# A change to a kernel

A Trainium2 kernel in raw Bass. Each change is traced through the code before it is run; then its result is given, and at the end why.

## The inputs

From the reference program:

~~~python
kernel_name = 'mk_gnn_resnorm_d2_gnn_r8_cd8d7b'
~~~

The reference program's inputs, by name, type and shape:

~~~text
x: float32 [1250, 1024]
src: int32 [40000]
dst: int32 [40000]
edge_type_2: int32 [40000]
L0_gnn_ln_weight: float32 [1024]
L0_gnn_W_rel: float32 [2, 1024, 286]
L0_gnn_W_root: float32 [1024, 286]
L0_gnn_conv_bias: float32 [286]
L0_gnn_wo_weight: float32 [286, 1024]
L1_gnn_ln_in_g: float32 [1024]
L1_gnn_ln_in_b: float32 [1024]
L1_gnn_W1: float32 [1024, 512]
L1_gnn_b1: float32 [512]
L1_gnn_W2: float32 [512, 256]
L1_gnn_b2: float32 [256]
L1_gnn_layer_Wa: float32 [3, 256, 256]
L1_gnn_layer_ba: float32 [3, 256]
L1_gnn_layer_Wb: float32 [3, 256, 256]
L1_gnn_layer_bb: float32 [3, 256]
L1_gnn_layer_ng: float32 [3, 256]
L1_gnn_layer_nb: float32 [3, 256]
L1_gnn_Wd1: float32 [256, 512]
L1_gnn_bd1: float32 [512]
L1_gnn_Wd2: float32 [512, 1024]
L1_gnn_bd2: float32 [1024]
L1_gnn_out_g: float32 [1024]
L1_gnn_out_b: float32 [1024]
~~~

## The kernel

This version passes the check below. Parts that the changes do not touch are left out, as marked.

~~~python
from contextlib import ExitStack
import concourse.bass as bass
from concourse import mybir
ALU = mybir.AluOpType
ACT = mybir.ActivationFunctionType
AX = mybir.AxisListType
F32 = mybir.dt.float32
F32R = mybir.dt.float32r
F16 = mybir.dt.float16
BF16 = mybir.dt.bfloat16
I32 = mybir.dt.int32
N, D, E = 1250, 1024, 40000
P = 125
T = N // P
PM = P // 16 * 16
KD = D // 128
R, F = 2, 286
FW = 3 * F
FH = FW // 2
FA = F // 2
YH = 2 * F + 4
FB = [128, 128, F - 256]
J = 4
H = 2
JH = J // H
LOW = 128
G = E // (P * J)
GP = G + 4
W = 11
NW = -(-N // W)
C = T * W
ND = N + 24
H1, HB, L = 512, 256, 3
K1, K2 = H1 // 128, HB // 128
SPAN = 16
ROUND = 1.5 * 2 ** 18
UG = KD + 1
PIECES = ((0, 1), (1, 2), (2, 4), (4, 6), (6, 8))
C0, CS = 374, 300
CH = [(0, 250), (250, 500), (750, 500)]
LAG = 3
EPS0, EPS = 1e-6, 1e-5
def graph_kernel(nc, x, src, dst, typ, ln_w, w_rel, w_root, conv_b, wo, g_in, b_in, w1, b1, w2, b2,
                 wa, ba, wb, bb, ng, nb, wd1, bd1, wd2, bd2, g_out, b_out, out):
    with ExitStack() as ctx:
        top = [16512]
        def at(off, name, shape, dt):
            return nc.alloc_sbuf_tensor_at(name, shape, dt, offset=off)
        def size(shape, dt):
            n = 2 if dt in (F16, BF16) else 4
            for k in shape[1:]:
                n *= k
            return -(-n // 32) * 32
        def stack(base, items):
            got = []
            for name, shape, dt in items:
                got.append(at(base, name, shape, dt))
                base += size(shape, dt)
            return got, base
# ... lines 60 to 85 left out
        (x1_rest, x1_first, wo_s, cb_b, ybuf, yT, tails, mv, small2, st2, b2_b, g_c, b_c, b1_c, ba_c, bd1_c), end2 = stack(root_base, [
# ... lines 87 to 89 left out
            ("b2_b", [P, HB], F32), ("g_c", [128, KD], F32), ("b_c", [128, KD], F32),
            ("b1_c", [128, K1], F32), ("ba_c", [128, K2], F32), ("bd1_c", [128, K1], F32)])
        def x_of(v):
            return (xt, xn)[v]
        def x1(t):
            return x1_first[:, t] if t < 6 else x1_rest[:, t - 6] if t < 9 else xt[:]
        adj1 = top[0] + size([P, T, ND], F32)
        adj1_end = top[0] + size([P, R, T, ND], F32)
        (w1_s, w2_s, xh, hT_m, r1T), end3 = stack(adj1, [
            ("w1_s", [128, KD, H1], F32), ("w2_s", [128, K1, HB], F32), ("xh", [128, 2, D], F32),
            ("hT_m", [128, 2, 4, 32 * KD], F32), ("r1T", [128, K1, 2 * P], F32)])
        (rT, wd1_s, wd2_s, nb_b, wb_s), end = stack(adj1, [
            ("rT", [128, K2, N], F32), ("wd1_s", [128, K2, H1], F32), ("wd2_s", [128, K1, D], F32),
            ("nb_b", [P, L, HB], F32), ("wb_s", [128, K2, HB], F32)])
        z_base = max(end, end3)
        (zT,), end = stack(z_base, [("zT", [128, K2, N], F32)])
        assert end <= adj1_end, (end, adj1_end)
        (xb,), end = stack(z_base, [("xb", [128, 2, 4, 32 * KD], F32)])
        assert end <= adj1_end
        adj_x = at(top[0], "adj_x", [P, R, T, ND], F32)
        (dT, h3T, x_bo, s5, ot), end5 = stack(top[0], [
            ("dT", [128, K1, 2 * P], F32), ("h3T", [128, K2, 2 * P], F32), ("x_bo", [P, 2, D], F32),
            ("s5", [P, 2, D], F32), ("ot", [P, 2, D], F32)])
        assert end5 <= adj1
# ... lines 114 to 122 left out
        assert end <= root_base
        (w5, junk), end = stack(y_base + size([P, T, HB], F32) + size([128, K2, HB], F32) + size([128, K1, 2 * P], F32), [
            ("w5", [P, 2, D], F32), ("junk", [P, D], F32)])
        assert end <= end4
        (dT_odd,), end = stack(y_base + size([P, T, HB], F32) + size([128, K2, HB], F32), [("dT_odd", [128, K1, 2 * P], F32)])
        assert end <= end4
        assert max(end1, end2) <= nc.sbuf_usable_end, (end1, end2, nc.sbuf_usable_end)
        wo_base = root_base + size([P, 9, D], F32)
        (bd2_b, go_b, bo_b, bb_b, ng_b), end5b = stack(wo_base, [
            ("bd2_b", [P, D], F32), ("go_b", [P, D], F32), ("bo_b", [P, D], F32),
            ("bb_b", [P, L, HB], F32), ("ng_b", [P, L, HB], F32)])
        assert end5b <= wo_base + size([P, 3, D], F32) + size([P, F], F32) + size([P, 5, F], F32)
        pb = ctx.enter_context(nc.psum_tensor("banks", [128, 8, 512], F32))
        def sem(name):
            return ctx.enter_context(nc.semaphore(name))
        def tiled(a):
            return a.rearrange("(t p) d -> t p d", p=P)
        def column(a):
            return a.rearrange("(k p) -> p k", p=128)
        def spread(a):
            return a.rearrange("(o d) -> o d", o=1).broadcast_to([P, a.shape[0]])
        x_t, out_t = tiled(x), tiled(out)
# ... lines 145 to 152 left out
        cb_in = sem("cb_in")
        wo_in, w2_in, wab_in, wd_in, rows_in, fin_in = (sem("wo_in"), sem("w2_in"), sem("wab_in"),
                                                        sem("wd_in"), sem("rows_in"), sem("fin_in"))
        w1_in = [sem(f"w1_in{f}") for f in range(K1)]
        iotas, adj_zero, small_set = sem("iotas"), sem("adj_zero"), sem("small_set")
        adj_rest = sem("adj_rest")
# ... lines 159 to 168 left out
        agg_mm, root_b, cnt_max, cnt_rcp, rel0_added, pre_elu, neg_part, elu_parts, elu_done = (
            sem(n) for n in ("agg_mm", "root_b", "cnt_max", "cnt_rcp", "rel0_added", "pre_elu",
                             "neg_part", "elu_parts", "elu_done"))
        adj_sum, adj_self, yT_ps, yT_copied, wo_mm, res_done, res_stats, res_mv = (
            sem(n) for n in ("adj_sum", "adj_self", "yT_ps", "yT_copied", "wo_mm", "res_done",
                             "res_stats", "res_mv"))
        ln1_sd, ln1_rstd, ln1_shift, x1_ready, x1_stats, x1_mv, ln2_sd, ln2_rstd, ln2_shift = (
            sem(n) for n in ("ln1_sd", "ln1_rstd", "ln1_shift", "x1_ready", "x1_stats", "x1_mv",
                             "ln2_sd", "ln2_rstd", "ln2_shift"))
        xh_ready, xhT_ps, hT_lo, hT_hi, r1_mm, r1_done, h_mm, h_done = (
            sem(n) for n in ("xh_ready", "xhT_ps", "hT_lo", "hT_hi", "r1_mm", "r1_done", "h_mm",
                             "h_done"))
        z_mm, z_lo, z_hi, wa_mm, r_lo, r_hi, wb_mm, z_b, z_stats, z_mv, z_sd, z_rstd = (
# ... lines 182 to 189 left out
                             "o_sq", "o_mv", "o_sd", "o_rstd"))
        o_gain, o_res, f_sq, f_mv, f_sd, f_rstd, f_shift, f_done, xo_done = (
            sem(n) for n in ("o_gain", "o_res", "f_sq", "f_mv", "f_sd", "f_rstd", "f_shift", "f_done",
                             "xo_done"))
        tails_set = sem("tails_set")
        half_done, out_half = sem("half_done"), sem("out_half")
        pad_in, xb_turned, xb_moved, hT_set = sem("pad_in"), sem("xb_turned"), sem("xb_moved"), sem("hT_set")
        def moved_to(c):
            return hT_m if c % 2 else hT_z
        out_done = [sem(f"out_done{u}") for u in range(2)]
        def window(b, q):
            return pb[0:P, b, q * R * C:(q + 1) * R * C].rearrange("p (r b w) -> p r b w", r=R, w=W)
        def wait_apart(eng, s, value):
            eng.wait_ge(s, 1)
            eng.wait_ge(s, value)
        block = ctx.enter_context(nc.Block())
        row_parts = (slice(0, PM), slice(PM, P))
        def load_w(eng, q):
            ks = slice(*PIECES[q])
            part = slice(ks.start * 128, ks.stop * 128)
            eng.dma_start(w_all[:, ks, 0:F], w_root[part].rearrange("(k p) f -> p k f", p=128)).then_inc(w_in[q], 16)
            for r in range(R):
                eng.dma_start(w_all[:, ks, (r + 1) * F:(r + 2) * F],
                              w_rel[r, part].rearrange("(k p) f -> p k f", p=128)).then_inc(w_in[q], 16)
        def r1_of(c, f):
            n = 128 if c else P
            return pb[:, 4 + f % 2, 0:2 * n].rearrange("p (u n) -> p u n", u=2)[:, :, 0:P]
        def zeros(n):
            return zero[:, 0:1].rearrange("p (a b) -> p a b", a=1).broadcast_to([P, T, n])
        @block.sync
        def _(sp):
            def load_x(t, v):
                for rows in row_parts:
                    sp.dma_start(x_of(v)[rows], x_t[t][rows]).then_inc(xs_in[v], 16)
            sp.dma_start(lnw8[:], ln_w.rearrange("(k p) -> k p", p=128)).then_inc(lnw_in, 16)
            load_x(0, 0)
            load_w(sp, 0)
            for a, d, done in ((dst_i, dst, dst_in), (src_i, src, src_in), (typ_i, typ, typ_in)):
                sp.dma_start(a[:], d.rearrange("(g e) -> g e", g=G)).then_inc(done, 16)
            for q in range(1, len(PIECES)):
                load_w(sp, q)
            load_x(1, 1)
            for u in range(2):
                sp.dma_start(xh[P:128, u], x_t[0][0:128 - P]).then_inc(pad_in, 16)
            with sp.Fori(0, T // 2 - 1) as i:
                for v in range(2):
                    sp.wait_ge(xnT_ps, i * 4 + 2 * v + 2)
                    sp.wait_ge(xn_sq, i * 2 + v + 1)
                    for rows in row_parts:
                        sp.dma_start(x_of(v)[rows], x_t[bass.ds(i * 2 + v + 2, 1), rows].rearrange("o p d -> (o p) d")).then_inc(xs_in[v], 16)
            sp.wait_ge(xnT_ps, 2 * T - 2)
            sp.wait_ge(xn_sq, T - 1)
            for rows in row_parts:
                sp.dma_start(xt[rows], x_t[0][rows]).then_inc(x_in, 16)
            sp.wait_ge(adj_done, 1)
            sp.wait_ge(proj_mm, 1 + 2 * T)
            sp.dma_start(cb_b[:], spread(conv_b)).then_inc(cb_in, 16)
            sp.dma_start(wo_s[:, 0:2, :], wo[0:256].rearrange("(k p) d -> p k d", p=128)).then_inc(wo_in, 16)
            for q in range(2):
                sp.dma_start(wo_s[32 * q:32 * q + FB[2], 2, q * 512:(q + 1) * 512],
                             wo[256:F, q * 512:(q + 1) * 512]).then_inc(wo_in, 16)
            vectors = ((g_c, g_in), (b_c, b_in), (b1_c, b1), (bd1_c, bd1))
            def next_x(t):
                sp.wait_ge(res_done, t)
                for rows in row_parts:
                    sp.dma_start(xt[rows], x_t[t][rows]).then_inc(x_in, 16)
            for t in range(1, T - 1):
                next_x(t)
                if t <= len(vectors):
                    a, d = vectors[t - 1]
                    with nc.allow_non_contiguous_dma(reason="vectors onto the partitions, 4 bytes each"):
                        sp.dma_start(a[:], column(d)).then_inc(consts_in, 16)
            sp.dma_start(b2_b[:], spread(b2)).then_inc(consts_in, 16)
            sp.wait_ge(agg_mm, T)
            sp.wait_ge(adj_sum, T)
            for f in range(K1):
                cols = slice(f * 128, (f + 1) * 128)
                sp.dma_start(w1_s[:, :, cols], w1[:, cols].rearrange("(k p) f -> p k f", p=128)).then_inc(w1_in[f], 16)
                if f == 1:
                    next_x(T - 1)
            sp.dma_start(w2_s[:], w2.rearrange("(k p) f -> p k f", p=128)).then_inc(w2_in, 16)
            def weights_of(i):
                sp.dma_start(wb_s[:], wb[i].rearrange("(k p) f -> p k f", p=128)).then_inc(wab_in, 16)
                with nc.allow_non_contiguous_dma(reason="a vector onto the partitions, 4 bytes each"):
                    sp.dma_start(ba_c[:], column(ba[i])).then_inc(wab_in, 16)
            def spread_rows(a, d):
                sp.dma_start(a[:], d.rearrange("l d -> (l d)").rearrange("(o d) -> o d", o=1)
                             .broadcast_to([P, L * HB]).rearrange("p (l d) -> p l d", l=L)).then_inc(rows_in, 16)
            sp.wait_ge(rel0_added, T)
            sp.dma_start(wa_s[:], wa[0].rearrange("(k p) f -> p k f", p=128)).then_inc(wab_in, 16)
            sp.wait_ge(wo_mm, 1 + 2 * T)
            for a, d in ((bd2_b, bd2), (go_b, g_out), (bo_b, b_out)):
                sp.dma_start(a[:], spread(d)).then_inc(fin_in, 16)
            spread_rows(bb_b, bb)
            spread_rows(ng_b, ng)
            def move(c):
                sp.wait_ge(xb_turned, 2 * c)
                if c >= 3:
                    sp.wait_ge(r1_mm, 1 + (c - 1) * K1)
                for g in range(4):
                    for q in range(4):
                        sp.dma_start(moved_to(c)[g * 32:(g + 1) * 32, :, q],
                                     xb[q * 32:(q + 1) * 32, :, g]).then_inc(xb_moved, 16)
            for c in range(1, T // 2):
                move(c)
            sp.wait_ge(h_mm, 1 + T)
            weights_of(0)
            spread_rows(nb_b, nb)
            sp.dma_start(wd1_s[:], wd1.rearrange("(k p) f -> p k f", p=128)).then_inc(wd_in, 16)
            sp.dma_start(wd2_s[:], wd2.rearrange("(k p) f -> p k f", p=128)).then_inc(wd_in, 16)
            for i in range(1, L):
                sp.wait_ge(wb_mm, T * i)
                sp.dma_start(wa_s[:], wa[i].rearrange("(k p) f -> p k f", p=128)).then_inc(wab_in, 16)
                weights_of(i)
            for t in range(T - 1):
                sp.wait_ge(f_done, t + 1)
                for rows in row_parts:
                    sp.dma_start(out_t[t][rows], ot[rows, t % 2]).then_inc(out_done[t % 2], 16)
            sp.wait_ge(f_done, T)
            for rows in row_parts:
                sp.dma_start(out_t[T - 1][rows, 512:D], ot[rows, (T - 1) % 2, 512:D]).then_inc(out_done[(T - 1) % 2], 16)
            for u in range(2):
                sp.wait_ge(out_done[u], 32 * T // 2)
            sp.wait_ge(out_half, 32)
        @block.gpsimd
        def _(pool):
            pool.iota(iota_r[:], [[1, 128]], base=0, channel_multiplier=0,
                      allow_small_or_imprecise_dtypes=True).then_inc(iotas, 1)
            pool.iota(iota_i[:], [[0, 1]], base=0, channel_multiplier=1,
                      allow_small_or_imprecise_dtypes=True).then_inc(iotas, 1)
            pool.wait_ge(small_set, 4)
            pool.iota(iota_c[:], [[16, R], [1, T], [32, W], [0, JH]], base=0, channel_multiplier=0,
                      allow_small_or_imprecise_dtypes=True).then_inc(iotas, 1)
            for c0 in (0, YH - 2):
                pool.tensor_scalar(y_hi[:, :, c0:c0 + 2], zero[:, 0:1].rearrange("p (a b) -> p a b", a=1).broadcast_to([P, T, 2]),
                                   1.0, None, ALU.add).then_inc(ones_set, 1)
            def second_norm(t):
                pool.wait_ge(ln2_shift, t + 1)
                if 2 <= t < 4:
                    pool.wait_ge(xhT_ps, 2 * t - 2)
                if t >= 4:
                    pool.wait_ge(xb_turned, t - 3)
                pool.tensor_scalar(xh[0:P, t % 2], x1(t), small2[:, 2, t:t + 1], small2[:, 3, t:t + 1],
                                   ALU.mult, ALU.add).then_inc(xh_ready, 1)
            def low_part(t, made):
                pool.wait_ge(hi_done, made)
                pool.tensor_tensor(h_lo[:, t], h[:, t], h_hi[:, t], ALU.subtract).then_inc(lo_done, 1)
            def with_bd2(t):
                pool.wait_ge(xh_ready, t + 1)
                pool.tensor_tensor(x1(t), x1(t), bd2_b[:], ALU.add).then_inc(xb_done, 1)
            pool.wait_ge(adj_sum, T)
            for t in range(4):
                second_norm(t)
            pool.wait_ge(fin_in, 48)
            pool.tensor_tensor(bo_b[:], bo_b[:], bd2_b[:], ALU.subtract).then_inc(bo_less, 1)
            for c in range(T // 2):
                for t in (2 * c + 4, 2 * c + 5):
                    if t < T:
                        second_norm(t)
                for t in (2 * c, 2 * c + 1):
                    low_part(t, t + 1)
                for t in (2 * c, 2 * c + 1):
                    with_bd2(t)
            with pool.Fori(1, L) as i:
                for t in range(T):
                    low_part(t, i * T + t + 1)
            pool.wait_ge(z_mm, L * len(CH))
            pool.wait_ge(bo_less, 1)
            pool.wait_ge(xb_done, T)
            for t in range(T):
                if t >= 2:
                    pool.wait_ge(o_res, t - 1)
                pool.tensor_tensor(x_bo[:, t % 2], x1(t), bo_b[:], ALU.add).then_inc(xo_done, 1)
        @block.scalar
        def _(act):
            for s in (xnT_copied, y_copied, hT_lo, r1_done, d1_done):
                act.sem_inc(s, 1)
            def filled(r, cols, n):
                return act.activation(adj[:, r, :, cols], zeros(n), ACT.Copy)
            def squares(t, v):
                act.wait_ge(xs_in[v], 32)
                act.activation(junk1[:], x_of(v)[:], ACT.Square, accum_out=small1[:, v:v + 1]).then_inc(xn_sq, 1)
            def root_of(t, v):
                act.wait_ge(xn_sq, t + 1)
                act.activation(small1[:, 2 + v:3 + v], small1[:, v:v + 1], ACT.Sqrt, bias=eps0[:, 0:1],
                               scale=1.0 / D).then_inc(xn_sd, 1)
            def weigh(q):
                for i in range(4):
                    k = 4 * q + i
                    ins = act.activation(xnT[:, k], pb[:, 6 + q, i * P:(i + 1) * P], ACT.Copy,
                                         scale=lnw[:, k:k + 1])
                ins.then_inc(xnT_copied, 1)
            def evacuate(t, v):
                wait_apart(act, proj_mm, 1 + t * 2 + 2)
                act.wait_ge(xn_rstd, t + 1)
                root, hi = y_root[:, bass.ds(t, 1)], y_hi[:, bass.ds(t, 1)]
                root, hi = root.rearrange("p o f -> p (o f)"), hi.rearrange("p o f -> p (o f)")
                rstd = small1[:, 4 + v:5 + v]
                act.activation(root, pb[0:P, 2 + 2 * v, 0:F], ACT.Copy, scale=rstd)
                act.activation(hi[:, 2:2 + FA], pb[0:P, 2 + 2 * v, F:FH], ACT.Copy, scale=rstd)
                act.activation(hi[:, 2 + FA:2 + 2 * F], pb[0:P, 3 + 2 * v, 0:FH], ACT.Copy, scale=rstd).then_inc(y_copied, 1)
            def tile_of_1(t, v, uses, last, cleared=None):
                act.wait_ge(xnT_ps, t * 2 + 2)
                act.wait_ge(proj_mm, 1 + t * 2)
                weigh(1)
                if not last:
                    act.wait_ge(xs_in[1 - v], uses)
                    act.activation(junk1[:], x_of(1 - v)[:], ACT.Square,
                                   accum_out=small1[:, 1 - v:2 - v]).then_inc(xn_sq, 1)
                    act.wait_ge(xn_rstd, t)
                    root_of(t + 1, 1 - v)
                    act.wait_ge(xnT_ps, t * 2 + 3)
                    act.wait_ge(proj_mm, 1 + t * 2 + 1)
                    weigh(0)
                if cleared is not None:
                    filled(1 - v, bass.ds(cleared, CS), CS).then_inc(adj_rest, 1)
                evacuate(t, v)
            act.wait_ge(small_set, 1)
            act.activation(small1[:, 6:7], eps0[:, 0:1], ACT.Sqrt)
            act.wait_ge(small_set, 3)
            filled(0, slice(0, C0), C0).then_inc(adj_zero, 1)
            act.wait_ge(lnw_ps, 1)
            act.copy(lnw[:], pb[:, 4, 480:480 + KD]).then_inc(lnw_set, 1)
            act.wait_ge(lnw_set, 1)
            act.wait_ge(xnT_ps, 1)
            weigh(0)
            act.wait_ge(xnT_ps, 2)
            weigh(1)
            squares(0, 0)
            root_of(0, 0)
            act.wait_ge(xnT_ps, 3)
            act.wait_ge(proj_mm, 1 + 1)
            weigh(0)
            act.wait_ge(codes_ready, 1)
            act.copy(farC[:, 0:G], pb[0:P, 1, 0:J * G].rearrange("p (j g) -> p g j", j=J)).then_inc(far_copied, 1)
            squares(1, 1)
            root_of(1, 1)
            evacuate(0, 0)
            with act.Fori(0, T // 2 - 2) as i:
                tile_of_1(i * 2 + 1, 1, i * 32 + 64, False, i * CS + C0)
                tile_of_1(i * 2 + 2, 0, i * 32 + 64, False, i * CS + C0)
            for t in (T - 3, T - 2):
                tile_of_1(t, t % 2, 32 * ((t + 1) // 2) + 32, False)
            tile_of_1(T - 1, 1, None, True)
            def elu_parts_of(t):
                act.wait_ge(neg_part, t + 1)
                act.activation(ybuf[:, 2], ybuf[:, 1], ACT.Exp)
                act.activation(ybuf[:, 3], ybuf[:, 0], ACT.Relu).then_inc(elu_parts, 1)
            def turned(t):
                act.wait_ge(yT_ps, t + 1)
                act.wait_ge(wo_mm, 1 + 2 * t)
                act.copy(yT[:, 0:2].rearrange("p k n -> p (k n)"), pb[:, 4, 0:2 * P])
                act.copy(yT[0:64, 2], pb[0:64, 4, 2 * P:3 * P]).then_inc(yT_copied, 1)
            def first_sd(t):
                act.wait_ge(res_mv, t + 1)
                act.activation(small2[:, 0, t:t + 1], mv[:, t, 1:2], ACT.Sqrt, bias=epsc[:, 0:1]).then_inc(ln1_sd, 1)
            def first_norm(t):
                act.wait_ge(ln1_shift, t + 1)
                act.activation(x1(t), x1(t), ACT.Identity, scale=small2[:, 0, t:t + 1],
                               bias=small2[:, 1, t:t + 1]).then_inc(x1_ready, 1)
            def second_sd(t):
                act.wait_ge(x1_mv, t + 1)
                act.activation(small2[:, 2, t:t + 1], mv[:, t, 3:4], ACT.Sqrt, bias=epsc[:, 0:1]).then_inc(ln2_sd, 1)
            def weigh_first(c):
                act.wait_ge(r1_mm, 1 + c * K1)
                act.wait_ge(xhT_ps, c * 4 + 1)
                for i in range(4):
                    ins = act.activation(hT[:, i, 0:P], pb[:, 0, i * P:(i + 1) * P], ACT.Identity,
                                         scale=g_c[:, i:i + 1], bias=b_c[:, i:i + 1])
                ins.then_inc(hT_lo, 1)
            def weigh_moved(t):
                c, u = t // 2, t % 2
                act.wait_ge(xb_moved, 256 * c)
                for k in range(KD):
                    part = moved_to(c)[:, u, :, k * 32:(k + 1) * 32]
                    ins = act.activation(part, part, ACT.Identity, scale=g_c[:, k:k + 1], bias=b_c[:, k:k + 1])
                ins.then_inc(hT_set, 1)
            def relus_of_3(c, blocks):
                for f in blocks:
                    if f == 0:
                        act.wait_ge(h_mm, 1 + c * 2)
                    act.wait_ge(r1_mm, 1 + c * K1 + f + 1)
                    act.activation(r1T[:, f].rearrange("p (u n) -> p u n", u=2), r1_of(c, f),
                                   ACT.Relu, bias=b1_c[:, f:f + 1]).then_inc(r1_done, 1)
# ... lines 474 to 500 left out
            def high_part(t, made):
                act.wait_ge(h_done, 1 + made)
                act.copy(h_hi[:, t], h[:, t]).then_inc(hi_done, 1)
# ... lines 504 to 515 left out
            def z_copies(i):
                for c, (c0, n) in enumerate(CH):
                    act.wait_ge(z_mm, i * 3 + c + 1)
                    act.copy(zT[:, 0, c0:c0 + n], pb[:, c, 0:n]).then_inc(z_lo, 1)
            def relus_of_a(i, c):
                c0, n = CH[c]
                for f in range(K2 if c == 2 else 1):
                    act.wait_ge(wa_mm, i * 6 + 2 * c + f + 1)
                    act.activation(rT[:, f, c0:c0 + n], pb[:, 3 * f + c, 0:n], ACT.Relu,
                                   bias=ba_c[:, f:f + 1]).then_inc(r_lo, 1)
            def z_deviation(i, t):
                act.wait_ge(z_mv, i * T + t + 1)
                act.activation(small4[:, 2 + t % 2:3 + t % 2], mv4[:, t % 2, 1:2], ACT.Sqrt,
                               bias=epsc[:, 0:1]).then_inc(z_sd, 1)
# ... lines 530 to 541 left out
            def copies(c):
                act.wait_ge(h3T_ps, c + 1)
                act.wait_ge(d1_mm, 1 + c * K1)
                act.copy(h3T[:].rearrange("p k (u n) -> p u k n", u=2),
                         pb[:, 0 if c < 2 else 6, 0:4 * P].rearrange("p (u k n) -> p u k n", u=2, k=K2)).then_inc(h3T_done, 1)
            def relus(c, blocks):
                for f in blocks:
                    if f == 0 and c > 1:
                        act.wait_ge(d2_mm, 1 + 2 * (c - 1))
                    act.wait_ge(d1_mm, 1 + c * K1 + f + 1)
                    act.activation((dT, dT_odd)[c % 2][:, f], pb[:, f % 2, 0:2 * P], ACT.Relu,
                                   bias=bd1_c[:, f:f + 1]).then_inc(d1_done, 1)
            def deviation(t, m, mean, squares, done):
                u = t % 2
                act.wait_ge(mean, t + 1)
                act.activation(junk[:], s5[:, u], ACT.Square, bias=mv5[:, u, m + 1:m + 2],
                               accum_out=sd5[:, u, m + 1:m + 2]).then_inc(squares, 1)
                act.wait_ge(squares, t + 1)
                act.activation(sd5[:, u, m:m + 1], sd5[:, u, m + 1:m + 2], ACT.Sqrt, bias=epsc[:, 0:1],
                               scale=1.0 / D).then_inc(done, 1)
            def o_deviation(t):
                deviation(t, 0, o_mv, o_sq, o_sd)
            def f_deviation(t):
                deviation(t, 2, f_mv, f_sq, f_sd)
            def last_norm(t):
                act.wait_ge(f_shift, t + 1)
                if t >= 2:
                    act.wait_ge(out_done[t % 2], 32 * (t // 2))
                act.activation(ot[:, t % 2], s5[:, t % 2], ACT.Identity, scale=rs5[:, t % 2, 1:2],
                               bias=rs5[:, t % 2, 2:3]).then_inc(f_done, 1)
# ... lines 572 to 620 left out
        def _(pe):
            for s in (proj_mm, wo_mm, r1_mm, h_mm, d1_mm, d2_mm,):
                pe.sem_inc(s, 1)
            def turn_edges(f, a):
                for j in range(J):
                    ins = pe.transpose(pb[0:P, f, j * G:(j + 1) * G], a[:, j * P:(j + 1) * P], ident[0:G, 0:G])
                return ins
            def count(b):
                for q in range(H):
                    for j in range(JH):
                        ins = pe.matmul(pb[:, b, q * R * C:(q + 1) * R * C], oh_low[:, b, q, :, j],
                                        oh_code[:, b, q, :, j], start=(j == 0), stop=(j == JH - 1))
                return ins
            def turn(q, v):
                for i in range(4):
                    k = 4 * q + i
                    ins = pe.transpose(pb[:, 6 + q, i * P:(i + 1) * P], x_of(v)[:, k * 128:(k + 1) * 128], ident[0:P, 0:P])
                ins.then_inc(xnT_ps, 1)
            def products(u, v):
                for n in range(2):
                    ins = pe.matmul(pb[0:P, 2 + 2 * v + n, 0:FH], xnT[:, u], w_all[:, u, n * FH:(n + 1) * FH],
                                    start=(u == 0), stop=(u == KD - 1))
                if u in (3, KD - 1):
                    ins.then_inc(proj_mm, 1)
            def tile_of_1(t, v, g0, odd, rows, uses):
                def row(r):
                    pe.wait_ge(onehots, g0 + r + 1)
                    pe.wait_ge(counts_free, g0 + r + 1)
                    count((odd + r) % 2).then_inc(counts_mm, 1)
# ... lines 650 to 665 left out
            def warm(n, bank):
                flat = oh_code[:, 0].rearrange("p q c j -> p (q c j)")
                for _i in range(n):
                    pe.matmul(pb[:, bank, 0:2 * R * C], flat[:, 0:128], flat[:, 0:2 * R * C], start=True, stop=True)
# ... lines 670 to 709 left out
            def turn_elu(t):
                pe.wait_ge(elu_done, t + 1)
                for i in range(2):
                    pe.transpose(pb[:, 4, i * P:(i + 1) * P], ybuf[:, 4, i * 128:(i + 1) * 128], ident[0:P, 0:P])
                pe.transpose(pb[0:64, 4, 2 * P:3 * P], tails[:], ident[0:P, 0:P]).then_inc(yT_ps, 1)
            def project(t):
# ... lines 716 to 722 left out
                for q in range(2):
                    rows = slice(32 * q, 32 * q + FB[2])
                    ins = pe.matmul(pb[0:P, 5 + q], yT[rows, 2], wo_s[rows, 2, q * 512:(q + 1) * 512],
                                    start=False, stop=True)
                    ins.then_inc(wo_mm, 1)
            def turn_chunk(c):
                for u in range(2):
                    pe.wait_ge(xh_ready, c * 2 + u + 1)
                    for q in range(2):
                        for i in range(4):
                            k = 4 * q + i
                            ins = pe.transpose(pb[:, 2 * u + q, i * P:(i + 1) * P],
                                               xh[0:P, u, k * 128:(k + 1) * 128], ident[0:P, 0:P])
                        ins.then_inc(xhT_ps, 1)
            def chunk_of_3(c, last):
# ... lines 738 to 740 left out
                else:
                    pe.wait_ge(hT_set, 2 * c)
                pe.wait_ge(r1_done, 1 + c * K1)
                for f in range(K1):
                    if f == 1:
                        pe.wait_ge(res_done, T)
                    if f >= 2:
                        pe.wait_ge(r1_done, 1 + c * K1 + f - 1)
                    pe.wait_ge(w1_in[f], 16)
                    for k in range(KD):
# ... lines 751 to 753 left out
                        else:
                            ins = pe.matmul(pb[:, 4 + f % 2, 0:256].rearrange("p (u q n) -> p u q n", u=2, q=4), w,
                                            moved_to(c)[:, :, :, k * 32:(k + 1) * 32], start=(k == 0), stop=(k == KD - 1))
                    ins.then_inc(r1_mm, 1)
                pe.wait_ge(r1_done, 1 + c * K1 + K1)
                pe.wait_ge(w2_in, 16)
                pe.wait_ge(h_done, 1 + c * 2)
                for u in range(2):
                    for k in range(K1):
                        ins = pe.matmul(pb[0:P, 6 + u, 0:HB], r1T[:, k, u * P:(u + 1) * P], w2_s[:, k],
                                        start=(k == 0), stop=(k == K1 - 1))
                    ins.then_inc(h_mm, 1)
            def relations(kind, a):
# ... lines 767 to 805 left out
            def passes(s):
                if s < T - 1:
                    return [(False, c, f, part) for f in range(K2) for part in (h_hi, h_lo)
                            for c in range(len(CH))]
                return [(True, c, f, part) for c in range(len(CH)) for f in range(K2)
                        for part in (h_hi, h_lo)]
# ... lines 812 to 827 left out
            def first(i, c):
                c0, n = CH[c]
                pe.wait_ge(z_lo, i * 3 + c + 1)
                pe.wait_ge(z_hi, i * 3 + c + 1)
                for f in range(K2):
                    for k in range(K2):
                        ins = pe.matmul(pb[:, 3 * f + c, 0:n], wa_s[:, k, f * 128:(f + 1) * 128],
                                        zT[:, k, c0:c0 + n], start=(k == 0), stop=(k == K2 - 1))
                    ins.then_inc(wa_mm, 1)
            def second(i, t):
                c = [c for c, (c0, n) in enumerate(CH) if c0 <= t * P < c0 + n][0]
                pe.wait_ge(r_lo, i * 4 + (1, 2, 4)[c])
                pe.wait_ge(r_hi, i * 2 + (1, 2, 2)[c])
                pe.wait_ge(z_b, 1 + i * T + max(t - 1, 0))
                for k in range(K2):
                    ins = pe.matmul(pb[0:P, 6 + t % 2, 0:HB], rT[:, k, t * P:(t + 1) * P], wb_s[:, k],
                                    start=(k == 0), stop=(k == K2 - 1))
                ins.then_inc(wb_mm, 1)
# ... lines 846 to 867 left out
            def turn_h(c):
# ... lines 869 to 872 left out
                elif c == 1:
                    pe.wait_ge(h3T_done, c)
                    pe.wait_ge(d1_done, 1 + (c - 1) * K1 + 3)
                elif c == 2:
                    pe.wait_ge(z_b, 1 + L * T)
# ... lines 878 to 884 left out
            def decode_1(c, f):
                if f == 0:
                    pe.wait_ge(h3T_done, c + 1)
                    pe.wait_ge(d1_done, 1 + c * K1)
                if f >= 2:
                    pe.wait_ge(d1_done, 1 + c * K1 + f - 1)
                for k in range(K2):
                    ins = pe.matmul(pb[:, f % 2, 0:2 * P], wd1_s[:, k, f * 128:(f + 1) * 128], h3T[:, k],
                                    start=(k == 0), stop=(k == K2 - 1))
                ins.then_inc(d1_mm, 1)
            def decode_2(c, u, q):
                if q == 0:
                    pe.wait_ge(d1_done, 1 + c * K1 + K1)
                    if c > 0:
                        pe.wait_ge(o_sum, 2 * (c - 1) + u + 1)
                for k in range(K1):
                    ins = pe.matmul(pb[0:P, 2 + 2 * u + q], (dT, dT_odd)[c % 2][:, k, u * P:(u + 1) * P],
                                    wd2_s[:, k, q * 512:(q + 1) * 512],
                                    start=(k == 0), stop=(k == K1 - 1))
                if q == 1:
                    ins.then_inc(d2_mm, 1)
# ... lines 906 to 916 left out
            pe.wait_ge(wd_in, 32)
            for f in range(K1):
                decode_1(0, f)
            second(i, 5)
# ... lines 921 to 949 left out
        def _(dve):
# ... lines 951 to 967 left out
            def step(ins):
                ins.then_inc(prep, 1)
                steps[0] += 1
                dve.wait_ge(prep, steps[0])
            def halves(a):
                return a[:].rearrange("g (q e) -> g q e", q=H)
# ... lines 974 to 996 left out
            def sift(ins):
                ins.then_inc(crowd, 1)
                crowds[0] += 1
                dve.wait_ge(crowd, crowds[0])
            NG = G * H
            NS = NG - SPAN
# ... lines 1003 to 1015 left out
            def spread_out(a, g, n):
                return a[:, bass.ds(g, 1)].rearrange("p o (q j) -> p (o q) j", q=H).rearrange(
                    "p q (o j) -> p q o j", o=1).broadcast_to([P, H, n, JH])
            def both(a, n):
                return a[:].rearrange("p (o n) j -> p o n j", o=1).broadcast_to([P, H, n, JH])
            def lows(g, b):
                return dve.tensor_tensor(oh_low[:, b], both(iota_l, LOW), spread_out(edge[:, 0], g, LOW), ALU.is_equal)
            def codes(g, b, code):
                return dve.tensor_tensor(oh_code[:, b], both(iota_c, R * C), spread_out(code, g, R * C), ALU.is_equal)
# ... lines 1025 to 1028 left out
            def bases(g):
                return nc.values_load_multi_w_load_instructions(
                    mini[0:1, bass.ds(g * H, H)], engines=[mybir.EngineType.DVE], min_val=0, max_val=N,
                    skip_runtime_bounds_check_because="the least dst of a half row, and every dst is a node")[1]
            def low_part(t, v):
                dve.wait_ge(y_copied, 1 + t + 1)
                hi, lo = y_hi[:, bass.ds(t, 1)], y_lo[:, bass.ds(t, 1)]
                hi, lo = hi.rearrange("p o f -> p (o f)"), lo.rearrange("p o f -> p (o f)")
                rstd = small1[:, 4 + v:5 + v]
                dve.scalar_tensor_tensor(lo[:, 0:FA], pb[0:P, 2 + 2 * v, F:FH], rstd, hi[:, 2:2 + FA], ALU.mult, ALU.subtract)
                dve.scalar_tensor_tensor(lo[:, FA:2 * F], pb[0:P, 3 + 2 * v, 0:FH], rstd, hi[:, 2 + FA:2 + 2 * F],
                                         ALU.mult, ALU.subtract).then_inc(y_split, 1)
            def place(base, b, q, placed, done):
                if placed:
                    cols = adj[:, :, :, bass.ds(base[q], W)]
                    dve.tensor_tensor(cols, cols, window(b, q), ALU.add).then_inc(done, 1)
                else:
                    dve.sem_inc(done, 1)
# ... lines 1047 to 1064 left out
            def counted(placed):
                with dve.Fori(0, T // 2 - 1) as i:
                    dve.wait_ge(adj_rest, i * 2 + 2)
                    tile_of_1(i * 2 + 1, 1, i * (2 * UG), 0, UG, placed)
                    tile_of_1(i * 2 + 2, 0, i * (2 * UG) + UG, UG % 2, UG, placed)
                tile_of_1(T - 1, 1, (T - 2) * UG, 0, G - (T - 2) * UG, placed)
# ... lines 1071 to 1093 left out
            def after_counts():
                dve.memset(small1[:, 7:8], 0.0).then_inc(adj_done, 1)
                low_part(T - 1, 1)
                dve.wait_ge(cb_in, 16)
                dve.wait_ge(y_copied, 1 + T)
                dve.memset(tails[:], 0.0).then_inc(tails_set, 1)
                dve.wait_ge(tails_set, 1)
            sums, below, exps, above, elu = (ybuf[:, i] for i in range(5))
            def twice(a):
                return a[:, 256:F].rearrange("p (o n) -> p o n", o=1).broadcast_to([P, 2, FB[2]])
            def relations(t, b, adj):
                dve.tensor_tensor(sums, y_root[:, t], cb_b[:], ALU.add).then_inc(root_b, 1)
                dve.wait_ge(agg_mm, t + 1)
                counts = pb[0:P, 2 * b:2 * b + 2].rearrange("p r c -> p (r c)")[:, 0:512 + F + 1:512 + F]
                dve.tensor_scalar(rc[:, 0], counts, 1.0, None, ALU.max).then_inc(cnt_max, 1)
                dve.wait_ge(cnt_max, t + 1)
                dve.reciprocal(rc[:, 1], rc[:, 0]).then_inc(cnt_rcp, 1)
                dve.wait_ge(cnt_rcp, t + 1)
                dve.wait_ge(root_b, t + 1)
                dve.scalar_tensor_tensor(sums, pb[0:P, 2 * b, 2:F + 2], rc[:, 1, 0:1], sums, ALU.mult, ALU.add).then_inc(rel0_added, 1)
                dve.wait_ge(rel0_added, t + 1)
                dve.scalar_tensor_tensor(sums, pb[0:P, 2 * b + 1, 0:F], rc[:, 1, 1:2], sums, ALU.mult, ALU.add).then_inc(pre_elu, 1)
                dve.wait_ge(pre_elu, t + 1)
                dve.tensor_scalar(below, sums, 0.0, None, ALU.min).then_inc(neg_part, 1)
                cols = slice(t * P, (t + 1) * P)
                dve.tensor_tensor(adj[:, 0, :, cols], adj[:, 0, :, cols], adj[:, 1, :, cols], ALU.add).then_inc(adj_sum, 1)
                dve.wait_ge(elu_parts, t + 1)
                if t > 0:
                    dve.wait_ge(yT_ps, t)
                dve.scalar_tensor_tensor(elu[:, 0:256], exps[:, 0:256], -1.0, above[:, 0:256], ALU.add, ALU.add)
                dve.scalar_tensor_tensor(tails[:].rearrange("p (q n) -> p q n", q=2)[:, :, 0:FB[2]], twice(exps), -1.0,
                                         twice(above), ALU.add, ALU.add).then_inc(elu_done, 1)
                dve.wait_ge(adj_sum, t + 1)
                dve.tensor_tensor(adj[:, 0, t, cols], adj[:, 0, t, cols], ident[0:P, 0:P], ALU.add).then_inc(adj_self, 1)
            def residual(t):
                dve.wait_ge(wo_mm, 1 + 2 * (t + 1))
                dve.wait_ge(x_in, 32 * (t + 1))
                dve.scalar_tensor_tensor(x1(t), xt[:], 2.0, pb[0:P, 5:7].rearrange("p a b -> p (a b)"),
                                         ALU.mult, ALU.add).then_inc(res_done, 1)
                dve.wait_ge(res_done, t + 1)
                dve.bn_stats(st2[:, 0], x1(t)[:, 0:512])
                dve.bn_stats(st2[:, 1], x1(t)[:, 512:D]).then_inc(res_stats, 1)
                dve.wait_ge(res_stats, t + 1)
                dve.bn_aggr(mv[:, t, 0:2], st2[:].rearrange("p a b -> p (a b)")).then_inc(res_mv, 1)
                dve.wait_ge(res_mv, t + 1)
            def shift(t, m, r, sd, rstd, done):
                dve.wait_ge(sd, t + 1)
                dve.reciprocal(small2[:, r, t:t + 1], small2[:, r, t:t + 1]).then_inc(rstd, 1)
                dve.wait_ge(rstd, t + 1)
                dve.scalar_tensor_tensor(small2[:, r + 1, t:t + 1], mv[:, t, m:m + 1], -1.0, small2[:, r, t:t + 1],
                                         ALU.mult, ALU.mult).then_inc(done, 1)
            def first_shift(t):
                shift(t, 0, 0, ln1_sd, ln1_rstd, ln1_shift)
            def second_stats(t):
                dve.wait_ge(x1_ready, t + 1)
                dve.bn_stats(st2[:, 0], x1(t)[:, 0:512])
                dve.bn_stats(st2[:, 1], x1(t)[:, 512:D]).then_inc(x1_stats, 1)
                dve.wait_ge(x1_stats, t + 1)
                dve.bn_aggr(mv[:, t, 2:4], st2[:].rearrange("p a b -> p (a b)")).then_inc(x1_mv, 1)
                dve.wait_ge(x1_mv, t + 1)
            def second_shift(t):
                shift(t, 2, 2, ln2_sd, ln2_rstd, ln2_shift)
            def weigh_turned(c):
                dve.wait_ge(r1_mm, 1 + c * K1)
                for u, q in ((0, 1), (1, 0), (1, 1)):
                    dve.wait_ge(xhT_ps, c * 4 + 2 * u + q + 1)
                    for i in range(4):
                        k = 4 * q + i
                        ins = dve.tensor_scalar(hT[:, k, u * P:(u + 1) * P], pb[:, 2 * u + q, i * P:(i + 1) * P],
                                                g_c[:, k:k + 1], b_c[:, k:k + 1], ALU.mult, ALU.add)
                ins.then_inc(hT_hi, 1)
            def turn_blocks(t):
                u = t % 2
                dve.wait_ge(xh_ready, t + 1)
                if t < 4:
                    dve.wait_ge(pad_in, 32)
                else:
                    dve.wait_ge(xb_moved, 256 * (t // 2 - 1))
                dve.transpose(xb[:, u].rearrange("p g (k e) -> p k g e", e=32),
                              xh[:, u].rearrange("p (k g e) -> p k g e", g=4, e=32)).then_inc(xb_turned, 1)
            def first_h(c):
                for u in range(2):
                    dve.wait_ge(h_mm, 1 + c * 2 + u + 1)
                    dve.tensor_tensor(h[:, bass.ds(c * 2 + u, 1)].rearrange("p o d -> p (o d)"),
                                      pb[0:P, 6 + u, 0:HB], b2_b[:], ALU.add).then_inc(h_done, 1)
            def aggregated(adj):
                for t in range(T):
                    relations(t, t % 2, adj)
                    last = t == T - 1
                    if t > 1 and not last:
                        second_stats(t - 2)
                    if t > 0:
                        residual(t - 1)
                    if t > 1 and not last:
                        second_shift(t - 2)
                    if t > 0 and not last:
                        first_shift(t - 1)
            def into_encoder():
                dve.wait_ge(consts_in, 16 * 5)
                weigh_turned(0)
                first_shift(T - 2)
                residual(T - 1)
                second_stats(T - 3)
                second_shift(T - 3)
                first_shift(T - 1)
                second_stats(T - 2)
                second_shift(T - 2)
                second_stats(T - 1)
                second_shift(T - 1)
                dve.wait_ge(adj_self, T)
                turn_blocks(2)
                turn_blocks(3)
                first_h(0)
                dve.memset(rs0[:], 0.0).then_inc(adj_full, 1)
            dve.wait_ge(big_ready, 1)
            fine = dve.value_load(bign[0:1, 1:2], min_val=0, max_val=1)
            with dve.If(fine > 0):
                counted(True)
                after_counts()
                aggregated(adj)
                into_encoder()
            with dve.Else():
                counted(False)
                dve.wait_ge(adj_rest, 2 * (T // 2 - 1))
                dve.memset(adj_x[:], 0.0).then_inc(wide_set, 1)
                dve.wait_ge(wide_set, 1)
                far_counted()
                after_counts()
                aggregated(adj_x)
                into_encoder()
            for c in range(1, T // 2):
                if c + 1 < T // 2:
                    turn_blocks(2 * c + 2)
                    turn_blocks(2 * c + 3)
                first_h(c)
            def row(a, i):
                return a[:, bass.ds(i, 1)].rearrange("p o d -> p (o d)")
            def layer(i, last):
                for c, (c0, n) in enumerate(CH):
                    dve.wait_ge(z_mm, i * 3 + c + 1)
                    dve.tensor_copy(zT[:, 1, c0:c0 + n], pb[:, 3 + c, 0:n]).then_inc(z_hi, 1)
                for c, (c0, n) in enumerate(CH[0:2]):
                    dve.wait_ge(wa_mm, i * 6 + 2 * c + 2)
                    dve.tensor_scalar(rT[:, 1, c0:c0 + n], pb[:, 3 + c, 0:n],
                                      ba_c[:, 1:2], 0.0,
                                      ALU.add, ALU.max).then_inc(r_hi, 1)
                dve.wait_ge(rows_in, 48)
                def stats(t):
                    v = i * T + t + 1
                    dve.wait_ge(wb_mm, v)
                    dve.tensor_tensor(zt[:, t % 2], pb[0:P, 6 + t % 2, 0:HB], row(bb_b, i), ALU.add).then_inc(z_b, 1)
                    dve.wait_ge(z_b, 1 + v)
                    dve.bn_stats(st4[:, t % 2], zt[:, t % 2]).then_inc(z_stats, 1)
                    wait_apart(dve, z_stats, v)
                    dve.bn_aggr(mv4[:, t % 2], st4[:, t % 2]).then_inc(z_mv, 1)
                def update(t):
                    v = i * T + t + 1
                    dve.wait_ge(z_mv, v)
                    dve.scalar_tensor_tensor(zt[:, 2 + 2 * (t % 2)], zt[:, t % 2], mv4[:, t % 2, 0:1], row(ng_b, i),
                                             ALU.subtract, ALU.mult).then_inc(z_gain, 1)
                    dve.wait_ge(z_sd, v)
                    dve.reciprocal(small4[:, t % 2:t % 2 + 1], small4[:, 2 + t % 2:3 + t % 2]).then_inc(z_rstd, 1)
                    dve.wait_ge(z_rstd, v)
                    dve.wait_ge(z_gain, v)
                    dve.scalar_tensor_tensor(zt[:, 3], zt[:, 2 + 2 * (t % 2)], small4[:, t % 2:t % 2 + 1], row(nb_b, i),
                                             ALU.mult, ALU.add).then_inc(z_bias, 1)
                    dve.wait_ge(z_bias, v)
                    dve.scalar_tensor_tensor(h[:, t], zt[:, 3], 0.0, h[:, t], ALU.max, ALU.add).then_inc(h_done, 1)
                stats(0)
                for t in range(T):
                    if t + 1 < T and not (last and t == 1):
                        stats(t + 1)
                    update(t)
                    if last and t == 1:
                        stats(t + 1)
            with dve.Fori(0, L - 1) as i:
                layer(i, False)
            layer(L - 1, True)
            def decoded(t):
                u = t % 2
                dve.wait_ge(d2_mm, 1 + t + 1)
                dve.wait_ge(xb_done, t + 1)
                if t >= 2:
                    dve.wait_ge(f_done, t - 1)
                dve.scalar_tensor_tensor(s5[:, u], pb[0:P, 2 + 2 * u:4 + 2 * u].rearrange("p a b -> p (a b)"), 1.0,
                                         x1(t), ALU.mult, ALU.add, accum_out=mv5[:, u, 0:1]).then_inc(o_sum, 1)
                dve.wait_ge(o_sum, t + 1)
                dve.tensor_scalar(mv5[:, u, 1:2], mv5[:, u, 0:1], -1.0 / D, None, ALU.mult).then_inc(o_mv, 1)
            def last_shift(t):
                u = t % 2
                dve.wait_ge(f_sd, t + 1)
                dve.reciprocal(rs5[:, u, 1:2], sd5[:, u, 2:3]).then_inc(f_rstd, 1)
                dve.wait_ge(f_rstd, t + 1)
                dve.tensor_tensor(rs5[:, u, 2:3], mv5[:, u, 3:4], rs5[:, u, 1:2], ALU.mult).then_inc(f_shift, 1)
            def weighed(t):
                u = t % 2
                dve.wait_ge(o_mv, t + 1)
                dve.scalar_tensor_tensor(w5[:, u], s5[:, u], mv5[:, u, 1:2], go_b[:], ALU.add, ALU.mult).then_inc(o_gain, 1)
                dve.wait_ge(o_sd, t + 1)
                dve.reciprocal(rs5[:, u, 0:1], sd5[:, u, 0:1]).then_inc(o_rstd, 1)
                dve.wait_ge(o_rstd, t + 1)
                dve.wait_ge(xo_done, t + 1)
                dve.wait_ge(o_gain, t + 1)
                dve.scalar_tensor_tensor(s5[:, u], w5[:, u], rs5[:, u, 0:1], x_bo[:, u], ALU.mult,
                                         ALU.add, accum_out=mv5[:, u, 2:3]).then_inc(o_res, 1)
                dve.wait_ge(o_res, t + 1)
                dve.tensor_scalar(mv5[:, u, 3:4], mv5[:, u, 2:3], -1.0 / D, None, ALU.mult).then_inc(f_mv, 1)
            dve.wait_ge(fin_in, 48)
            for t in range(T):
                decoded(t)
                if t > 0:
                    last_shift(t - 1)
                weighed(t)
            last_shift(T - 1)
            u = (T - 1) % 2
            dve.wait_ge(f_shift, T)
            dve.wait_ge(out_done[u], 32 * ((T - 1) // 2))
            dve.tensor_scalar(ot[:, u, 512:D], s5[:, u, 512:D], rs5[:, u, 1:2], rs5[:, u, 2:3], ALU.mult,
                              ALU.add).then_inc(f_done, 1)
_INS = ['x', 'src', 'dst', 'edge_type_2', 'L0_gnn_ln_weight', 'L0_gnn_W_rel', 'L0_gnn_W_root',
        'L0_gnn_conv_bias', 'L0_gnn_wo_weight', 'L1_gnn_ln_in_g', 'L1_gnn_ln_in_b', 'L1_gnn_W1',
        'L1_gnn_b1', 'L1_gnn_W2', 'L1_gnn_b2', 'L1_gnn_layer_Wa', 'L1_gnn_layer_ba',
        'L1_gnn_layer_Wb', 'L1_gnn_layer_bb', 'L1_gnn_layer_ng', 'L1_gnn_layer_nb', 'L1_gnn_Wd1',
        'L1_gnn_bd1', 'L1_gnn_Wd2', 'L1_gnn_bd2', 'L1_gnn_out_g', 'L1_gnn_out_b']
def kernel(**inputs):
# ... lines 1319 to 1324 left out
    for name in _INS:
        a = _np.ascontiguousarray(inputs[name])
        arrays[f"in_{name}"] = a
        args.append(nc.dram_tensor(f"in_{name}", a.shape, _mybir.dt.from_np(a.dtype), kind="ExternalInput").ap())
    out = nc.dram_tensor("out_x", (N, D), F32, kind="ExternalOutput").ap()
# ... lines 1330 to 1333 left out
~~~

## The check

Each version is built for the chip and then run in the instruction-level simulator with its race detector on. The run must end, and the outputs must be finite and agree with the reference within bounds. A version can fail by a data race, a semaphore race, a deadlock, NaN or inf, wrong values, a read of memory that it has not written, or a refusal by the build. The simulator fills memory that was never written with NaN and refuses most reads of bytes that still belong to an earlier tile. The race detector takes semaphore waits and drains, with what follows from them, as order. Queue order serves between TensorE's matmuls and transposes, except in the row-tile case below; on another engine it does not order a compute instruction's write after an earlier compute instruction's read, whatever the distance. It also counts as data races, when nothing orders them, two engines on one PSUM bank and 32-partition quadrant, reads included; two matmuls from different row tiles of one tiling mode into one bank and quadrant; and two Pool instructions in which different Q7 cores both read or both write the same 16 partitions, the cores being counted from each operand's start partition. A wait on an engine's compute instruction covers its earlier compute instructions. Most reads of SBUF or PSUM bytes last written under another tensor's name are refused, padding included.

## Change 1, to the kernel above

~~~diff
--- before.py
+++ after.py
@@ -277,20 +277,21 @@
                              .broadcast_to([P, L * HB]).rearrange("p (l d) -> p l d", l=L)).then_inc(rows_in, 16)
             sp.wait_ge(rel0_added, T)
             sp.dma_start(wa_s[:], wa[0].rearrange("(k p) f -> p k f", p=128)).then_inc(wab_in, 16)
+            def move(c):
+                sp.wait_ge(xb_turned, 2 * c)
+                if c >= 2:
+                    sp.wait_ge(r1_mm, 1 + (c - 1) * K1)
+                for g in range(4):
+                    for q in range(4):
+                        sp.dma_start(moved_to(c)[g * 32:(g + 1) * 32, :, q],
+                                     xb[q * 32:(q + 1) * 32, :, g]).then_inc(xb_moved, 16)
+            move(1)
             sp.wait_ge(wo_mm, 1 + 2 * T)
             for a, d in ((bd2_b, bd2), (go_b, g_out), (bo_b, b_out)):
                 sp.dma_start(a[:], spread(d)).then_inc(fin_in, 16)
             spread_rows(bb_b, bb)
             spread_rows(ng_b, ng)
-            def move(c):
-                sp.wait_ge(xb_turned, 2 * c)
-                if c >= 3:
-                    sp.wait_ge(r1_mm, 1 + (c - 1) * K1)
-                for g in range(4):
-                    for q in range(4):
-                        sp.dma_start(moved_to(c)[g * 32:(g + 1) * 32, :, q],
-                                     xb[q * 32:(q + 1) * 32, :, g]).then_inc(xb_moved, 16)
-            for c in range(1, T // 2):
+            for c in range(2, T // 2):
                 move(c)
             sp.wait_ge(h_mm, 1 + T)
             weights_of(0)
@@ -338,12 +339,12 @@
                 pool.wait_ge(xh_ready, t + 1)
                 pool.tensor_tensor(x1(t), x1(t), bd2_b[:], ALU.add).then_inc(xb_done, 1)
             pool.wait_ge(adj_sum, T)
-            for t in range(4):
+            for t in range(6):
                 second_norm(t)
             pool.wait_ge(fin_in, 48)
             pool.tensor_tensor(bo_b[:], bo_b[:], bd2_b[:], ALU.subtract).then_inc(bo_less, 1)
             for c in range(T // 2):
-                for t in (2 * c + 4, 2 * c + 5):
+                for t in (2 * c + 6, 2 * c + 7):
                     if t < T:
                         second_norm(t)
                 for t in (2 * c, 2 * c + 1):
@@ -1191,6 +1192,8 @@
             def into_encoder():
                 dve.wait_ge(consts_in, 16 * 5)
                 weigh_turned(0)
+                turn_blocks(2)
+                turn_blocks(3)
                 first_shift(T - 2)
                 residual(T - 1)
                 second_stats(T - 3)
@@ -1201,8 +1204,8 @@
                 second_stats(T - 1)
                 second_shift(T - 1)
                 dve.wait_ge(adj_self, T)
-                turn_blocks(2)
-                turn_blocks(3)
+                turn_blocks(4)
+                turn_blocks(5)
                 first_h(0)
                 dve.memset(rs0[:], 0.0).then_inc(adj_full, 1)
             dve.wait_ge(big_ready, 1)
@@ -1222,9 +1225,9 @@
                 aggregated(adj_x)
                 into_encoder()
             for c in range(1, T // 2):
-                if c + 1 < T // 2:
-                    turn_blocks(2 * c + 2)
-                    turn_blocks(2 * c + 3)
+                if c + 2 < T // 2:
+                    turn_blocks(2 * c + 4)
+                    turn_blocks(2 * c + 5)
                 first_h(c)
             def row(a, i):
                 return a[:, bass.ds(i, 1)].rearrange("p o d -> p (o d)")
~~~

### Trace

1. The hunks, in order.
 - SP: `move` is defined earlier. Its r1_mm guard goes from c >= 3 to c >= 2. `move(1)` is issued before the wo_mm wait, and the loop becomes c = 2..4. Touched: xb, hT_m/hT_z, xb_turned, xb_moved, r1_mm.
 - Pool: `second_norm` runs for t = 0..5 up front, then 2c+6 and 2c+7. Touched: xh, ln2_shift, xh_ready.
 - DVE `into_encoder`: `turn_blocks(2)`, `(3)` come after `weigh_turned(0)`, and `(4)`, `(5)` come after the adj_self wait.
 - DVE loop: `turn_blocks(2c+4)`, `(2c+5)` if c+2 < 5.

2. Coverage of tiles. DVE turns 2,3 and 4,5 in `into_encoder`, then 6,7 at c=1, 8,9 at c=2 and none at c=3,4. That gives xb_turned = 8, the same order and total as before. Pool normalises 0..5, then 6,7 at c=0 and 8,9 at c=1, which is 10 increments of xh_ready. SP moves chunks 1..4, so xb_moved reaches 1024.

3. Does the early write of xb hit adj bytes still in use? xb starts at z_base, at or above `adj1 = top[0] + size([P, T, ND], F32)`, the second relation's half. Before `into_encoder`, `relations(9)` has executed `dve.wait_ge(agg_mm, 10)`, so the PE aggregation is complete. It has also executed `dve.wait_ge(adj_sum, 10)`, so DVE's own reads of adj[:, 1] are complete. What the passed-over adj_self wait covers is `adj[:, 0, t, cols]`, in the first relation's half. `w1_s` was already loaded into the upper half on agg_mm and adj_sum alone. In the Else branch, adj_x has that layout at top[0], and its names go through the same two waits. The write is ordered.

4. Are hT_m and xh safe with the earlier move? `move(1)` targets hT_m in the same upper half, and SP itself waited agg_mm T and adj_sum T before w1_s. hT_m, xh and w1_s are stacked disjointly, and z_base lies past their end3, so xb overlaps none of them. The pad rows of xh, 125..127, come from two DMAs on pad_in. `turn_blocks(2)` and `(3)` wait for 32, so all 128 partitions have been written.

5. xh slot reuse by Pool.
 - t=2 waits xhT_ps 2 and t=3 waits 4, the PE reads of tiles 0 and 1.
 - t=4 waits xb_turned 1, the read of tile 2 from slot 0.
 - t=5 waits 2, t=6 waits 3 (tile 4), t=7 waits 4.
 - t=8 waits 5 and t=9 waits 6.
 Each write follows the completed read of its slot.

6. xb slot reuse by DVE. Tiles 2,3 are the first writes. Tile 4 waits `xb_moved >= 256 * (2 - 1)` = 256, and `move(1)` gives 4·4·16 = 256. Tile 6 waits 512 and tile 8 waits 768. Can increments of two moves mix, so that 256 is reached before `move(1)` has landed? `move(2)` waits xb_turned 4, and tiles 4,5 were turned only after 256 arrived. The same holds for 512 and 768, with `move(3)` behind xb_turned 6 and `move(4)` behind 8. The Trainium skill's DMA page warns that DMAs in flight sharing one semaphore can fill each other's counts. Here only the DMAs of one move are in flight together, and every waiter takes the full multiple.

7. hT buffers. `moved_to(2)` is hT_z. The old schedule turned tile 4 after `first_h(0)`, which implied chunk 0 was finished; the new one does not. Is the replacement enough? `move(2)` now waits r1_mm 1+4 = 5. With the start value 1 and one increment per f in 0..3, 5 means chunk 0's last first-layer matmul is complete, and so are its reads of hT and the ACT and DVE writes before them. `move(3)` waits 9 (chunk 1, hT_m) and `move(4)` waits 13 (chunk 2, hT_z). Where hT_z lies is left out. If it shares bytes with hT, 5 covers it. Other earlier users of the area would have to live past residual(9), adj_self 10 and r1_mm 5 to matter. No printed line shows such a one.

8. Deadlock around `move(1)`. SP waits xb_turned 2 and meanwhile holds back the fin_in and row loads. DVE needs consts_in 80, which SP issued before this point, and `weigh_turned(0)` needs xhT_ps 4, as before. Then come xh_ready 3 and 4. Pool's norms 2 and 3 need ln2_shift 3 and 4, and `aggregated` already emits shifts 0..6 (second_shift(t-2) for t = 2..8). They need xhT_ps 2 and 4 from PE, already required. fin_in is needed by Pool only after norm 5, so nothing before xb_turned 2 depends on it. SP's own `next_x(9)` waits res_done 9, met by residual(8) inside `aggregated`.

9. Deadlock around tiles 4,5. DVE now places them before `first_h(0)`. They need xh_ready 5 and 6: Pool norms 4 and 5 need ln2_shift 6 and xb_turned 2, both available. They also need xb_moved 256, whose DMAs need only xb_turned 2. Pool at c=0 then needs ln2_shift 8 and xb_turned 4, both from DVE before `first_h(0)`, and only afterwards waits hi_done. PE chunk 0 waits res_done 10, from residual(9). residual(9) is now behind tiles 2,3, but those need nothing from chunk 0.

10. Middle and last trips. At DVE c=1, tile 6 waits xb_moved 512, so `move(2)` needs r1_mm 5, and PE reaches that without `first_h(1)`. At c=2, tile 8 waits 768, so `move(3)` needs r1_mm 9. PE chunk 1 needs hT_set 2 from ACT after xb_moved 256, plus r1_done; its h_mm waits h_done 3, given by `first_h(0)`. Pool at c=1 waits xb_turned 5 and 6, and those tiles need xh_ready 7 and 8 from c=0. Pool's c=0 tail waits hi_done 2, from ACT after `first_h(0)`, and fin_in 48. No cycle appears. `move(4)` needs r1_mm 13, and SP's following h_mm wait is the old one. ACT's placement of `weigh_moved` and part of `chunk_of_3` are left out, but their waits are now met no later by data.

11. With_bd2 and x1. `with_bd2(t)` waits xh_ready t+1 and xb_done order is unchanged. bd2_b, bo_b and ng_b still load after wo_mm 21. `second_norm` at 4 and 5 reads x1(4), x1(5) behind ln2_shift, and `with_bd2` changes them only later, on the same 16-partition cores. No operand form is new.

12. Weighing. The riskiest new access is `move(2)` writing hT_z before `first_h(0)`. The guard `if c >= 2: sp.wait_ge(r1_mm, 1 + (c - 1) * K1)` closes it, with the hT_z address unseen as residue. The early xb write is closed by the agg_mm and adj_sum waits of `relations(9)`. No fault was found, so the forecast is a pass.

Verdict before the run: it passes the check (chance of passing: 86 in 100).

### Result

The version passed the check. It also gave the right result on a Trainium2 chip.

## Why change 1 passed

A near version failed with a data race:

~~~text
RaceCondition: Single-core race (core 0)
WRITE(hT_z_136) without proper synchronization with prior op READ(hT_135) which is PE instruction #1111, but this WRITE is only synchronized with PE instructions through #1102. The current op is SDMA packets on HWDGE queue of SP (qSPDynamicHW) engines 0,1,2,3,4,5,6,7,8,9,10,11,12,13,14,15 (#97 on engine 0).
Prior Instruction I-2902 :  PE Matmult wait:S[w1_in3]>=16 out=[dt.float32@banks_set+2560:[[4096, 128], [1, 250]]] in=[dt.float32@hT_135_set:[[2000, 128], [1, 250]], dt.float32@w1_s_106_set+384:[[4096, 128], [1, 128]]] start_tensor_calc=True stop_tensor_calc=False tile_size=(128, 128) tile_position=(0, 0) 
[cut]
~~~

From that version to this one:

~~~diff
--- before.py
+++ after.py
@@ -280,5 +280,5 @@
             def move(c):
                 sp.wait_ge(xb_turned, 2 * c)
-                if c >= 3:
+                if c >= 2:
                     sp.wait_ge(r1_mm, 1 + (c - 1) * K1)
                 for g in range(4):
~~~

The tightest place is the SP write of chunk 2 into `hT_z`. `moved_to(2)` returns `hT_z`, and the near version's message shows that this write meets bytes of `hT`, the buffer that chunk 0's first-layer matmuls read. Before the change, the blocks of tiles 4 and 5 were turned after `first_h(0)`, whose `dve.wait_ge(h_mm, 1 + c * 2 + u + 1)` implied that those matmuls had ended. Now `turn_blocks(4)` and `turn_blocks(5)` stand before `first_h(0)`, so `xb_turned` can reach 4 while chunk 0 is still running.

What replaces the lost order is `if c >= 2:` with `sp.wait_ge(r1_mm, 1 + (c - 1) * K1)`. For c = 2 it asks for 5: the start value 1 plus four increments, the last on the final first-layer matmul of chunk 0.

The near version kept `if c >= 3:`, so `move(2)` had no such wait. Its run reports `WRITE(hT_z_136)` by SDMA packets on the SP queue against `READ(hT_135)` by PE instruction #1111, ordered only through #1102. The printed matmul reads `hT` and `w1_s` at offset 384 and waits on `w1_in3`, which is the f = 3 block. The passing kernel could keep `c >= 3` because of its later turns.

The trace in hindsight. The forecast was right. Step 7 decided it: it saw that the new turn order drops the order implied by `first_h(0)`, and that r1_mm 5 covers chunk 0's reads of hT. Its open doubt, "Where hT_z lies is left out", is settled by the near version's message: hT_z shares bytes with hT.
Step 8 holds where it says "SP's own `next_x(9)` waits res_done 9, met by residual(8) inside `aggregated`": at t = 9 `residual(t - 1)` runs residual(8), the ninth increment. Step 10 misplaces one wait: `pool.wait_ge(fin_in, 48)` stands before Pool's loop over c, not in the tail of c = 0. SP issues those loads after `move(1)`, which needs only norms 2 and 3, so the finding of no cycle stands.
Steps 7, 9 and 10 lean partly on left-out lines of `chunk_of_3` and on ACT's unseen order; the passed run settles the absence of a deadlock on that schedule.

To carry over. When a producer step is hoisted ahead of a step whose wait also protected a reused buffer, check that the consumer DMA is still ordered after the last reader of that buffer, by its own wait or through another engine's wait, under every name that shares its bytes, from the first trip that writes it.
